# A change to a kernel

A Trainium2 kernel in raw Bass for eight cores. Each change is traced through the code before it is run; then its result is given, and at the end why.

## The reference

~~~python
import numpy as np
import jax
import jax.numpy as jnp
def _softmax(x, axis=-1):
    return jax.nn.softmax(x, axis=axis)
def _gelu(x):
    return jax.nn.gelu(x, approximate=True)
def _silu(x):
    return jax.nn.silu(x)
def _sigmoid(x):
    return jax.nn.sigmoid(x)
def _layernorm(x, axis=-1, eps=1e-05):
    m = jnp.mean(x, axis=axis, keepdims=True)
    v = jnp.var(x, axis=axis, keepdims=True)
    return (x - m) / jnp.sqrt(v + eps)
def _scatter_add(tgt, idx, src, axis=0):
    return tgt.at[idx].add(src)
def _segment_sum(src, seg, n):
    return jax.ops.segment_sum(src, seg, n)
kernel_name = 'mk_rec_standalone_d1_rec_r8_0b0195'
def setup_inputs(seed: int=0):
    np.random.seed(seed)
    _w = jnp.asarray
    def _rec_inputs():
        import jax
        import jax.numpy as jnp
        _rk = jax.random.key(seed)
        r_inputs = -0.000849101 + 1.0004 * jax.random.normal(jax.random.fold_in(_rk, 1), (512, 39, 16), jnp.float32)
        return r_inputs
    r_inputs = _rec_inputs()
    def _L0_rec_setup():
        import jax, jax.numpy as jnp
        import numpy as np
        B, F0, D = (256, 39, 16)
        CROSS = [128, 128, 128]
        key = jax.random.key(seed)
        k0, k1, k2, k3 = jax.random.split(key, 4)
        inputs = jax.random.normal(k0, (B, F0, D), dtype=jnp.float32)
        f0 = jax.random.normal(k1, (F0 * F0, CROSS[0]), dtype=jnp.float32) * 0.05
        f1 = jax.random.normal(k2, (CROSS[0] * F0, CROSS[1]), dtype=jnp.float32) * 0.05
        f2 = jax.random.normal(k3, (CROSS[1] * F0, CROSS[2]), dtype=jnp.float32) * 0.05
        return {'inputs': inputs, 'f0': f0, 'f1': f1, 'f2': f2}
    _L0_rec_all = _L0_rec_setup()
    _L0_rec_in = {k: v for k, v in _L0_rec_all.items() if k in ('f0', 'f1', 'f2')}
    del _L0_rec_all
    return {'r_inputs': r_inputs, 'L0_rec_f0': _L0_rec_in['f0'], 'L0_rec_f1': _L0_rec_in['f1'], 'L0_rec_f2': _L0_rec_in['f2']}
def reference(r_inputs, L0_rec_f0, L0_rec_f1, L0_rec_f2):
    import jax
    import jax.numpy as jnp
    def _L0_rec_ref(inputs, f0, f1, f2):
        import jax, jax.numpy as jnp
        import numpy as np
        B, F0, D = (256, 39, 16)
        CROSS = [128, 128, 128]
        filters = [f0, f1, f2]
        x0 = inputs
        xk = inputs
        outs = []
        for W in filters:
            b, f, d = x0.shape
            g = xk.shape[1]
            z = jnp.einsum('bfd,bgd->bfgd', x0, xk).reshape(b, f * g, d)
            cur = jnp.einsum('bpd,pm->bmd', z, W)
            outs.append(cur)
            xk = cur
        result = jnp.concatenate(outs, axis=1)
        return jnp.sum(result, axis=-1)
    y = _L0_rec_ref(r_inputs, L0_rec_f0, L0_rec_f1, L0_rec_f2)
    return y
_drawn_inputs = setup_inputs
def setup_inputs(seed=0):
    import zlib
    import numpy as np
    out = dict(_drawn_inputs(seed))
    spreads = {}
    factors = {}
    for name, (base, spread) in spreads.items():
        noise = np.random.default_rng([zlib.crc32(name.encode()), seed]).standard_normal(out[name].shape)
        drawn = base * np.exp(spread * noise) if base else spread * noise
        out[name] = jnp.asarray(drawn.astype(out[name].dtype))
    for name, factor in factors.items():
        out[name] = (out[name] * factor).astype(out[name].dtype)
    return out
~~~

## The kernel

This version passes the check below.

~~~python
from contextlib import ExitStack
import concourse.bass as bass
from concourse import mybir
ALU = mybir.AluOpType
ACT = mybir.ActivationFunctionType
F32 = mybir.dt.float32
F32R = mybir.dt.float32r
BF16 = mybir.dt.bfloat16
AX_X = mybir.AxisListType.X
NCORES = 8
BATCH, F, D, M = 512, 39, 16, 128
B = BATCH // NCORES
N = B * D
P = 128
SHIFTS = F // 2 + 1
SPT = P // F
ROWS = SPT * F
PT = -(-SHIFTS // SPT)
BW = N // 2
NB = N // BW
HEADS = 4
HW = N // HEADS
REST_ROW = 64
ROWS_HL = REST_ROW + F
SEL = F + SPT * PT - 1
W0_PARTS = [(0, 1), (1, 3), (3, 5), (5, 7)]
TILE = 128
TILES = N // TILE
BT = TILE // D
F1 = F + 1
GF = 4
PIECES = [(f, min(GF, F - f)) for f in range(0, F, GF)]
NG = len(PIECES)
HALF = GF * M // 2
S_PARTS = [[(0, F1)]] * (TILES - 1) + [[(0, 8), (8, F1)]]
CHAINS = 2
KINDS = ["svsvsvsvvv"] * (TILES - 1) + ["ssvsvsvvvv"]
STEPS = [(j, i) for j in range(TILES) for i in range(NG)]
V_STEPS = [(j, i) for j, i in STEPS if KINDS[j][i] == "v"]
S_STEPS = [(j, i) for j, i in STEPS if KINDS[j][i] != "v"]
V_AT = {step: k for k, step in enumerate(V_STEPS)}
S_AT = {step: k for k, step in enumerate(S_STEPS)}
V_OF = [[i for i in range(NG) if KINDS[j][i] == "v"] for j in range(TILES)]
S_OF = [[i for i in range(NG) if KINDS[j][i] == "s"] for j in range(TILES)]
V_OPS = [sum(PIECES[i][1] for _, i in V_STEPS[:k]) for k in range(len(V_STEPS) + 1)]
RING = 3
W2_LOADS = [(i, min(i + 2, NG)) for i in range(0, NG, 2)]
WARM, WARM_COLS = 40, 128
SHIFTED = [(0, t) for t in range(-1, PT)] + [(1, -1)]
Z1_PARTS = [(0, 2), (2, 4), (4, 6), (6, 7)]
LOADS = ["w0", "w1", "w2", "z0", "w3", "z1", "w4", "z2", "w5", "z3", "w6", "xcol", "w7", "w8", "w9"]
SHIFT_AT = {item: u for u, item in enumerate(SHIFTED)}
AHEAD = 5
NO_SHIFT = [(0, 3), (0, 4)]
SEL_PARTS = [(-1, 0), (0, 1), (1, 4)]
SEL_BY_ACT = (4, PT)
SYM_AFTER = [[], [], [0, 1, 2, 3]]
X_PARTS = [(0, SEL + N // 2), (SEL + N // 2, SEL + N)]
X1L_AT = {(1, 1): 1}
Y1_AT = {(2, 1): 1}
SUM_AT = {(j + 1, 6): j for j in range(TILES - 2)}
STORE_AT = {(j + 1, 9): j for j in range(TILES - 2)}
QUADS = 4
QUAD_F = [[10, 10, 10, 9], [8, 9, 11, 11]]
QUAD_OF = [[quad for r in range(max(counts)) for quad in range(QUADS) if r < counts[quad]] for counts in QUAD_F]
BH = B // 2
ADDS = [[(g, g - 1) for g in range(1, len(groups))] for groups in S_OF]
A_TILES = [j for j in range(TILES) if "a" in KINDS[j]]
S_MAX = [max(len(groups) for groups in S_OF[i::2]) for i in range(2)]
def added_at(j, g):
    return max(k + 1 for k, add in enumerate(ADDS[j]) if g in add)
def rows_of(t):
    return F * min(SPT, SHIFTS - SPT * t)
def cin(nc, xrows, xshift, xcols, xdiag, w0, w1, w2, y12t, y3):
    with ExitStack() as ctx:
        def sb(name, shape, dt=F32):
            return ctx.enter_context(nc.sbuf_tensor(name, shape, dt))
        def ps(name):
            return ctx.enter_context(nc.psum_tensor(name, [P, GF * M], F32))
        def sem(name):
            return ctx.enter_context(nc.semaphore(name))
        xrow = sb("xrow", [F, SEL + N])
        xhl = sb("xhl", [ROWS_HL, N], F32R)
        sel = sb("sel", [ROWS_HL, PT + 1, ROWS], F32R)
        base = sb("base", [ROWS, BW])
        z = sb("z", [ROWS, PT, N])
        w0pair = sb("w0pair", [P, PT, 2, M])
        w0sym = sb("w0sym", [ROWS, PT, M])
        w1raw = sb("w1raw", [P, F * M])
        w2raw = sb("w2raw", [P, F * M])
        w1h = sb("w1h", [P, F * M], F32R)
        w1l = sb("w1l", [P, F * M], F32R)
        x1h = sb("x1h", [P, N], F32R)
        x1l = sb("x1l", [P, N], F32R)
        xcol = sb("xcol", [P, TILES * F])
        acc = [sb(f"acc{i}", [P, CHAINS * M]) for i in range(2)]
        prod = [[sb(f"prod{i}_{g}", [P, GF * M]) for g in range(S_MAX[i])] for i in range(2)]
        first_group = sb("first_group", [P, GF * M])
        q = sb("q", [P, M])
        x2 = [sb(f"x2{i}", [P, M]) for i in range(2)]
        xd = sb("xd", [P, TILES * BT * F1])
        S = sb("S", [P, F1, B])
        y1 = sb("y1", [P, B])
        y3s = sb("y3s", [BH, 2, M])
        zeros = sb("zeros", [P, WARM_COLS], BF16)
        table = sb("table", [1, 8], BF16)
        vbank = [ps(f"vbank{i}") for i in range(RING)]
        sbank = [ps(f"sbank{i}") for i in range(RING)]
        l1bank = ps("l1bank")
        Sbank = ps("Sbank")
        Sbanks = [[l1bank if j in (0, 2) else Sbank, sbank[1]] for j in range(TILES)]
        y3bank = [l1bank, vbank[0]]
        l1out = [l1bank[:, :], Sbank[:, :]]
        shift_banks = [sbank[0], vbank[1], sbank[1], vbank[2]]
        base_bank = [vbank[0], sbank[2]]
        zeros_ready = sem("zeros_ready")
        table_ready = sem("table_ready")
        x_loaded = [sem(f"x_loaded{i}") for i in range(len(X_PARTS))]
        gap_ready = sem("gap_ready")
        head_ready = sem("head_ready")
        rest_ready = sem("rest_ready")
        sel_ready = sem("sel_ready")
        sel_act_ready = sem("sel_act_ready")
        shift_full = sem("shift_full")
        base_ready = sem("base_ready")
        w0_loaded = [sem(f"w0_loaded{i}") for i in range(len(W0_PARTS))]
        w1_loaded = [sem(f"w1_loaded{i}") for i in range(NG)]
        w2_loaded = [sem(f"w2_loaded{i}") for i in range(len(W2_LOADS))]
        z1_loaded = [sem(f"z1_loaded{i}") for i in range(len(Z1_PARTS))]
        xcol_loaded = sem("xcol_loaded")
        xd_loaded = sem("xd_loaded")
        w0sym_ready = sem("w0sym_ready")
        z_ready = sem("z_ready")
        l1_done = sem("l1_done")
        x1h_ready = sem("x1h_ready")
        x1l_ready = sem("x1l_ready")
        l1_free = sem("l1_free")
        w1h_ready = sem("w1h_ready")
        w1l_ready = sem("w1l_ready")
        v_full = sem("v_full")
        v_ops = sem("v_ops")
        s_full = sem("s_full")
        s_done = sem("s_done")
        first_sum_ready = sem("first_sum_ready")
        fold_ready = sem("fold_ready")
        last_x2_ready = sem("last_x2_ready")
        adds_done = [sem(f"adds_done{j}") for j in range(TILES)]
        q_ready = sem("q_ready")
        x2_ready = sem("x2_ready")
        S_full = sem("S_full")
        S_stored = sem("S_stored")
        y3_full = [sem(f"y3_full{quad}") for quad in range(QUADS)]
        y3_first = sem("y3_first")
        y3_summed = sem("y3_summed")
        y_stored = sem("y_stored")
        def cols(f, n):
            return slice(f * M, (f + n) * M)
        def S_in(j, part):
            f0, f1 = S_PARTS[j][part]
            return Sbanks[j][part][:, 0:BT * (f1 - f0)].rearrange("p (b f) -> p f b", f=f1 - f0)
        def load_w1(engine, i):
            f, n = PIECES[i]
            engine.dma_start(w1raw[:, cols(f, n)], w1[:, cols(f, n)]).then_inc(w1_loaded[i], 16)
        def load_z1(engine, part):
            t0, t1 = Z1_PARTS[part]
            r = rows_of(t1 - 1)
            engine.dma_start(z[0:r, t0:t1, BW:N], xshift[0:r, t0:t1, :]).then_inc(z1_loaded[part], 16)
        def shift_bank(k, t):
            return base_bank[k] if t < 0 else shift_banks[t % len(shift_banks)]
        def cols_of(k):
            return slice(k * BW, (k + 1) * BW)
        def sel_in(t0, t1):
            pitch = [SEL + N, F]
            if t0 < 0:
                return bass.AP(xrow, 0, [pitch, [0, SPT], [1, F]])
            return bass.AP(xrow, SPT * t0, [pitch, [SPT, t1 - t0], [1, SPT], [1, F]])
        def sel_out(row, t0, t1):
            if t0 < 0:
                return sel[row:row + F, 0, :].rearrange("p (s f) -> p s f", f=F)
            return sel[row:row + F, t0 + 1:t1 + 1, :].rearrange("p t (s f) -> p t s f", f=F)
        block = ctx.enter_context(nc.Block())
        @block.sync
        def _(sp):
            c0, c1 = X_PARTS[0]
            sp.dma_start(xrow[:, c0:c1], xrows[:, c0:c1]).then_inc(x_loaded[0], 16)
            for part, (t0, t1) in enumerate(W0_PARTS):
                sp.dma_start(w0pair[:, t0:t1, :, :], w0[:, t0:t1, :, :]).then_inc(w0_loaded[part], 16)
            for what in LOADS:
                if what == "xcol":
                    sp.dma_start(xcol[:, :], xcols[:, :]).then_inc(xcol_loaded, 16)
                elif what[0] == "z":
                    load_z1(sp, int(what[1]))
                else:
                    load_w1(sp, int(what[1]))
            sp.dma_start(xd[:, :], xdiag[:, :]).then_inc(xd_loaded, 16)
            for part, (i0, i1) in enumerate(W2_LOADS):
                at = slice(PIECES[i0][0] * M, sum(PIECES[i1 - 1]) * M)
                sp.dma_start(w2raw[:, at], w2[:, at]).then_inc(w2_loaded[part], 16)
            sp.wait_ge(l1_free, NB)
            sp.dma_start(y12t[0:M, :], y1[:, :]).then_inc(y_stored, 16)
            sp.wait_ge(y3_summed, QUADS - 1)
            sp.dma_start(y3[0:BH, :], y3s[:, 0, :]).then_inc(y_stored, 16)
            sp.wait_ge(S_stored, TILES - 1 + len(S_PARTS[-1]))
            sp.dma_start(y12t[M:2 * M, :], S[:, F, :]).then_inc(y_stored, 16)
            sp.wait_ge(y3_summed, 2 * (QUADS - 1))
            sp.dma_start(y3[BH:B, :], y3s[:, 1, :]).then_inc(y_stored, 16)
            sp.wait_ge(y_stored, 4 * 16)
        @block.tensor
        def _(pe):
            def shift(k, t):
                if t < 0:
                    pe.wait_ge(rest_ready, (k + 1) * HEADS // NB)
                if k == 0 and t in [a for a, _ in SEL_PARTS]:
                    pe.wait_ge(sel_ready, 2 * ([a for a, _ in SEL_PARTS].index(t) + 1))
                if (k, t) == (0, SEL_BY_ACT[0]):
                    pe.wait_ge(sel_act_ready, 2)
                if t >= len(shift_banks):
                    pe.wait_ge(z_ready, t - len(shift_banks) + 1)
                r = rows_of(max(t, 0))
                pe.matmul(shift_bank(k, t)[0:r, :], sel[:, t + 1, 0:r], xhl[:, cols_of(k)],
                          start=True, stop=True).then_inc(shift_full, 1)
            def layer1(k, t):
                r = rows_of(t)
                if k == 0 and t in [a for a, _ in W0_PARTS]:
                    pe.wait_ge(w0sym_ready, [a for a, _ in W0_PARTS].index(t) + 1)
                pe.wait_ge(z_ready, k * PT + t + 1)
                mm = pe.matmul(l1out[k], w0sym[0:r, t, :], z[0:r, t, cols_of(k)],
                               start=(t == 0), stop=(t == PT - 1))
                if t == PT - 1:
                    mm.then_inc(l1_done, 1)
            def scores(j, i):
                f, n = PIECES[i]
                if KINDS[j][i] == "v":
                    k, bank, full = V_AT[j, i], vbank, v_full
                else:
                    k, bank, full = S_AT[j, i], sbank, s_full
                if j == 0:
                    pe.wait_ge(w1l_ready, i + 1)
                if i == 0 and j * TILE % BW == 0:
                    pe.wait_ge(x1l_ready, j * TILE // BW + 1)
                if k >= RING and KINDS[j][i] == "v":
                    pe.wait_ge(v_ops, V_OPS[k - RING + 1])
                elif k >= RING:
                    pe.wait_ge(s_done, k - RING + 1)
                out = bank[k % RING][:, 0:n * M]
                at = slice(j * TILE, (j + 1) * TILE)
                h, l = x1h[:, at], x1l[:, at]
                wh, wl = w1h[:, cols(f, n)], w1l[:, cols(f, n)]
                if i % 2 == 0:
                    pe.matmul(out, h, wh, start=True, stop=False)
                    pe.matmul(out, h, wl, start=False, stop=False)
                    pe.matmul(out, l, wh, start=False, stop=True).then_inc(full, 1)
                else:
                    pe.matmul(out, l, wh, start=True, stop=False)
                    pe.matmul(out, h, wh, start=False, stop=False)
                    pe.matmul(out, h, wl, start=False, stop=True).then_inc(full, 1)
            def sum_d(j):
                if j == TILES - 1:
                    pe.wait_ge(last_x2_ready, 1)
                else:
                    pe.wait_ge(x2_ready, j + 1)
                if j == 0:
                    pe.wait_ge(xd_loaded, 16)
                if j < 2:
                    pe.wait_ge(l1_free, j + 1)
                else:
                    pe.wait_ge(S_stored, j - 1 if j < 4 else j)
                x = xd[:, j * BT * F1:(j + 1) * BT * F1].rearrange("p (b f) -> p b f", f=F1)
                for part, (f0, f1) in enumerate(S_PARTS[j]):
                    pe.matmul(Sbanks[j][part][:, 0:BT * (f1 - f0)], x2[j % 2][:, :], x[:, :, f0:f1],
                              start=True, stop=True).then_inc(S_full, 1)
            def keep_warm(bank, n):
                for _ in range(n):
                    pe.matmul(bank[:, 0:WARM_COLS], zeros[:, 0:P], zeros[:, :], start=True, stop=True)
            def fields_to_y3(half):
                for part in range(len(W2_LOADS)):
                    pe.wait_ge(w2_loaded[part], 16)
                for f in range(F):
                    if half == 0 and f == 0:
                        pe.wait_ge(S_stored, TILES // 2)
                    if half == 1 and f in [f0 for f0, _ in S_PARTS[-1]]:
                        pe.wait_ge(S_stored, TILES + [f0 for f0, _ in S_PARTS[-1]].index(f))
                    quad = QUAD_OF[half][f]
                    last = f == F - 1 - QUAD_OF[half][::-1].index(quad)
                    mm = pe.matmul(y3bank[half][BH * quad:BH * (quad + 1), 0:M], S[:, f, half * BH:(half + 1) * BH],
                                   w2raw[:, cols(f, 1)], start=(f < QUADS), stop=last)
                    if last:
                        mm.then_inc(y3_full[quad], 1)
            pe.wait_ge(zeros_ready, 1)
            keep_warm(vbank[0], WARM)
            for item in SHIFTED[:AHEAD]:
                shift(*item)
            todo = SHIFTED[AHEAD:]
            for k in range(NB):
                for t in range(PT):
                    layer1(k, t)
                    if todo and (k, t) not in NO_SHIFT:
                        shift(*todo.pop(0))
            for j, i in STEPS:
                scores(j, i)
                if (j, i) in SUM_AT:
                    sum_d(SUM_AT[j, i])
            sum_d(TILES - 2)
            fields_to_y3(0)
            pe.wait_ge(s_done, len(S_STEPS))
            sum_d(TILES - 1)
            fields_to_y3(1)
        @block.scalar
        def _(act):
            def head_w1(i):
                f, n = PIECES[i]
                act.wait_ge(w1_loaded[i], 16)
                act.activation(w1h[:, cols(f, n)], w1raw[:, cols(f, n)], ACT.Copy).then_inc(w1h_ready, 1)
            def head_x(part):
                at = slice(part * HW, (part + 1) * HW)
                act.activation(xhl[0:F, at], xrow[:, SEL + part * HW:SEL + (part + 1) * HW], ACT.Copy).then_inc(head_ready, 1)
            def copy_base():
                act.wait_ge(shift_full, SHIFT_AT[0, -1] + 1)
                act.activation(base[:, :], shift_bank(0, -1)[0:ROWS, :], ACT.Copy).then_inc(base_ready, 1)
            def head_x1(k):
                act.wait_ge(l1_done, k + 1)
                act.activation(x1h[:, cols_of(k)], l1out[k], ACT.Copy).then_inc(x1h_ready, 1)
            def store_S(j):
                for part, (f0, f1) in enumerate(S_PARTS[j]):
                    act.wait_ge(S_full, j + part + 1)
                    act.activation(S[:, f0:f1, j * BT:(j + 1) * BT], S_in(j, part), ACT.Copy).then_inc(S_stored, 1)
            def first_y3(half):
                act.wait_ge(y3_full[0], half + 1)
                act.activation(y3s[:, half, :], y3bank[half][0:BH, 0:M], ACT.Copy).then_inc(y3_first, 1)
            def wait_until_free(j, g):
                if j >= 2 and g == len(S_OF[j - 2]) - 1:
                    act.wait_ge(x2_ready, j - 1)
                elif j >= 2 and g < len(S_OF[j - 2]):
                    act.wait_ge(adds_done[j - 2], added_at(j - 2, g))
            def scale(j, i):
                k = S_AT[j, i]
                f, n = PIECES[i]
                if KINDS[j][i] == "a":
                    if A_TILES.index(j):
                        act.wait_ge(first_sum_ready, A_TILES.index(j))
                    out = first_group
                else:
                    g = S_OF[j].index(i)
                    out = prod[j % 2][g]
                    wait_until_free(j, g)
                act.wait_ge(s_full, k + 1)
                for e in range(n):
                    op = act.activation(out[:, e * M:(e + 1) * M], sbank[k % RING][:, e * M:(e + 1) * M],
                                        ACT.Copy, scale=xcol[:, j * F + f + e:j * F + f + e + 1])
                op.then_inc(s_done, 1)
            c0, c1 = X_PARTS[1]
            act.dma_start(xrow[:, c0:c1], xrows[:, c0:c1]).then_inc(x_loaded[1], 16)
            act.wait_ge(zeros_ready, 1)
            act.activation(table[:, :], zeros[0:1, 0:8], ACT.Copy).then_inc(table_ready, 1)
            act.wait_ge(gap_ready, 1)
            act.wait_ge(x_loaded[0], 16)
            head_x(0)
            head_x(1)
            act.wait_ge(gap_ready, 2)
            act.activation(sel_out(0, *SEL_BY_ACT), sel_in(*SEL_BY_ACT), ACT.Copy).then_inc(sel_act_ready, 1)
            act.activation(sel_out(REST_ROW, *SEL_BY_ACT), sel_in(*SEL_BY_ACT), ACT.Copy).then_inc(sel_act_ready, 1)
            copy_base()
            act.wait_ge(x_loaded[1], 16)
            head_x(2)
            head_x(3)
            for i in range(4):
                head_w1(i)
            head_x1(0)
            for i in range(4, NG):
                head_w1(i)
            head_x1(1)
            act.wait_ge(xcol_loaded, 16)
            for j, i in STEPS:
                if KINDS[j][i] != "v":
                    scale(j, i)
                if (j, i) in STORE_AT:
                    store_S(STORE_AT[j, i])
            store_S(TILES - 2)
            first_y3(0)
            store_S(TILES - 1)
            first_y3(1)
        @block.vector
        def _(dve):
            def rest_x(part):
                at = slice(part * HW, (part + 1) * HW)
                dve.wait_ge(head_ready, part + 1)
                dve.tensor_tensor(xhl[REST_ROW:ROWS_HL, at], xrow[:, SEL + part * HW:SEL + (part + 1) * HW], xhl[0:F, at].bitcast(F32),
                                  ALU.subtract).then_inc(rest_ready, 1)
            def products(k, t):
                r = rows_of(t)
                if k:
                    dve.wait_ge(z1_loaded[[t < t1 for _, t1 in Z1_PARTS].index(True)], 16)
                    if t == 0:
                        dve.wait_ge(shift_full, SHIFT_AT[k, -1] + 1)
                    shifted = z[0:r, t, cols_of(k)]
                    unshifted = shift_bank(k, -1)[0:r, :]
                else:
                    if t == 0:
                        dve.wait_ge(base_ready, 1)
                    dve.wait_ge(shift_full, SHIFT_AT[k, t] + 1)
                    shifted = shift_bank(k, t)[0:r, :]
                    unshifted = base[0:r, :]
                dve.tensor_tensor(z[0:r, t, cols_of(k)], shifted, unshifted, ALU.mult).then_inc(z_ready, 1)
            def rest_x1(k):
                dve.wait_ge(x1h_ready, k + 1)
                dve.tensor_tensor(x1l[:, cols_of(k)], l1out[k], x1h[:, cols_of(k)].bitcast(F32),
                                  ALU.subtract).then_inc(x1l_ready, 1)
            def sum_y1(k):
                at = slice(k * BW // D, (k + 1) * BW // D)
                dve.tensor_reduce(y1[:, at], l1out[k].rearrange("p (b d) -> p b d", d=D),
                                  AX_X, ALU.add).then_inc(l1_free, 1)
            def sum_y3(half):
                for quad in range(1, QUADS):
                    dve.wait_ge(y3_full[quad], half + 1)
                    if quad == 1:
                        dve.wait_ge(y3_first, half + 1)
                    else:
                        dve.wait_ge(y3_summed, half * (QUADS - 1) + quad - 1)
                    dve.tensor_tensor(y3s[:, half, :], y3bank[half][BH * quad:BH * (quad + 1), 0:M], y3s[:, half, :],
                                      ALU.add).then_inc(y3_summed, 1)
            def scale_and_sum(j, i):
                k = V_AT[j, i]
                f, n = PIECES[i]
                if i == V_OF[j][0] and j >= 2:
                    dve.wait_ge(x2_ready, j - 1)
                if i == V_OF[j][0] and j in A_TILES:
                    dve.wait_ge(s_done, S_AT[j, KINDS[j].index("a")] + 1)
                    dve.tensor_tensor(acc[j % 2][:, :], first_group[:, 0:HALF], first_group[:, HALF:2 * HALF],
                                      ALU.add).then_inc(first_sum_ready, 1)
                dve.wait_ge(v_full, k + 1)
                for e in range(n):
                    a = acc[j % 2][:, e % CHAINS * M:(e % CHAINS + 1) * M]
                    x = xcol[:, j * F + f + e:j * F + f + e + 1]
                    src = vbank[k % RING][:, e * M:(e + 1) * M]
                    if i == V_OF[j][0] and e < CHAINS and j not in A_TILES:
                        op = dve.tensor_scalar(a, src, x, None, ALU.mult)
                    else:
                        if i == V_OF[j][0] and e < CHAINS:
                            dve.wait_ge(first_sum_ready, A_TILES.index(j) + 1)
                        else:
                            dve.wait_ge(v_ops, V_OPS[k] + e + 1 - CHAINS)
                        op = dve.scalar_tensor_tensor(a, src, x, a, ALU.mult, ALU.add)
                    op.then_inc(v_ops, 1)
            def fold_last():
                j = TILES - 1
                dve.wait_ge(v_ops, V_OPS[V_AT[j, V_OF[j][-1]] + 1])
                dve.wait_ge(S_full, j - 1)
                dve.tensor_tensor(x2[j % 2][:, :], acc[j % 2][:, 0:M], acc[j % 2][:, M:2 * M],
                                  ALU.add).then_inc(fold_ready, 1)
                dve.wait_ge(fold_ready, 1)
                dve.wait_ge(q_ready, 1)
                dve.tensor_tensor(x2[j % 2][:, :], x2[j % 2][:, :], q[:, :], ALU.add).then_inc(last_x2_ready, 1)
            dve.memset(xhl[F // 32 * 32:REST_ROW, :].bitcast(F32), 0.0).then_inc(gap_ready, 1)
            dve.memset(sel[F // 32 * 32:REST_ROW, :, :].bitcast(F32), 0.0).then_inc(gap_ready, 1)
            dve.wait_ge(x_loaded[0], 16)
            rest_x(0)
            rest_x(1)
            products(0, 0)
            for t in range(1, 5):
                products(0, t)
            dve.wait_ge(x_loaded[1], 16)
            rest_x(2)
            rest_x(3)
            for t in range(5, PT):
                products(0, t)
            for t in range(3):
                products(1, t)
            rest_x1(0)
            for t in range(3, PT):
                products(1, t)
            sum_y1(0)
            dve.wait_ge(xcol_loaded, 16)
            for j, i in STEPS:
                if KINDS[j][i] == "v":
                    scale_and_sum(j, i)
                if (j, i) in X1L_AT:
                    rest_x1(X1L_AT[j, i])
                if (j, i) in Y1_AT:
                    sum_y1(Y1_AT[j, i])
            fold_last()
            sum_y3(0)
            sum_y3(1)
        @block.gpsimd
        def _(pool):
            def symmetrise(part):
                t0, t1 = W0_PARTS[part]
                pool.wait_ge(w0_loaded[part], 16)
                pool.tensor_tensor(w0sym[:, t0:t1, :], w0pair[0:ROWS, t0:t1, 0, :], w0pair[0:ROWS, t0:t1, 1, :],
                                   ALU.add).then_inc(w0sym_ready, 1)
            def rest_w1(i):
                f, n = PIECES[i]
                pool.wait_ge(w1h_ready, i + 1)
                pool.tensor_tensor(w1l[:, cols(f, n)], w1raw[:, cols(f, n)], w1h[:, cols(f, n)].bitcast(F32),
                                   ALU.subtract).then_inc(w1l_ready, 1)
            def add(j, k):
                into, other = ADDS[j][k]
                pool.wait_ge(s_done, S_AT[j, S_OF[j][into]] + 1)
                if k:
                    pool.wait_ge(adds_done[j], k)
                p, o = prod[j % 2][into], prod[j % 2][other]
                pool.tensor_tensor(p[:, :], o[:, :], p[:, :], ALU.add).then_inc(adds_done[j], 1)
            def fold(j):
                adds = ADDS[j]
                p = prod[j % 2][adds[-1][0]]
                pool.wait_ge(adds_done[j], len(adds))
                pool.tensor_tensor(p[:, 0:HALF], p[:, 0:HALF], p[:, HALF:2 * HALF], ALU.add).then_inc(adds_done[j], 1)
                pool.wait_ge(adds_done[j], len(adds) + 1)
                if j == TILES - 1:
                    pool.tensor_tensor(q[:, :], p[:, 0:M], p[:, M:2 * M], ALU.add).then_inc(q_ready, 1)
                    return
                pool.wait_ge(v_ops, V_OPS[V_AT[j, V_OF[j][-1]] + 1])
                pool.tensor_tensor(p[:, 0:HALF], p[:, 0:HALF], acc[j % 2][:, :], ALU.add).then_inc(adds_done[j], 1)
                if j >= 2:
                    pool.wait_ge(S_full, j - 1)
                pool.wait_ge(adds_done[j], len(adds) + 2)
                pool.tensor_tensor(x2[j % 2][:, :], p[:, 0:M], p[:, M:2 * M], ALU.add).then_inc(x2_ready, 1)
            pool.memset(zeros[:, :], 0.0).then_inc(zeros_ready, 1)
            pool.wait_ge(gap_ready, 2)
            pool.wait_ge(x_loaded[0], 16)
            pool.wait_ge(zeros_ready, 1)
            for part, (t0, t1) in enumerate(SEL_PARTS):
                if part:
                    pool.wait_ge(sel_ready, 2 * part)
                if part > 1 and SYM_AFTER[part - 1]:
                    pool.wait_ge(w0sym_ready, 1)
                pool.tensor_copy(sel_out(0, t0, t1), sel_in(t0, t1)).then_inc(sel_ready, 1)
                pool.wait_ge(sel_ready, 2 * part + 1)
                pool.tensor_copy(sel_out(REST_ROW, t0, t1), sel_in(t0, t1)).then_inc(sel_ready, 1)
                if part:
                    pool.wait_ge(sel_ready, 2 * part + 2)
                    for k in SYM_AFTER[part]:
                        symmetrise(k)
            for i in range(NG):
                rest_w1(i)
            for j in range(TILES):
                for k in range(len(ADDS[j])):
                    add(j, k)
                fold(j)
_INS = ["xrows", "xshift", "xcols", "xdiag", "w0", "w1", "w2"]
def kernel(r_inputs, L0_rec_f0, L0_rec_f1, L0_rec_f2):
    import numpy as np
    import concourse.bacc as bacc
    from concourse.bass_utils import run_bass_kernel_spmd
    x_all = np.asarray(r_inputs)
    f0 = np.asarray(L0_rec_f0).reshape(F, F, M)
    w0 = np.zeros((2, PT * SPT, F, M), f0.dtype)
    fs = np.arange(F)
    for s in range(SHIFTS):
        w0[0, s] = f0[fs, (fs + s) % F]
        if s:
            w0[1, s] = f0[(fs + s) % F, fs]
    w0 = w0.reshape(2, PT, ROWS, M).transpose(2, 1, 0, 3)
    w0 = np.concatenate([w0, np.zeros((P - ROWS, PT, 2, M), w0.dtype)])
    selects = (fs[:, None] == np.arange(SEL) % F).astype(f0.dtype)
    w1, w2 = (np.asarray(w).reshape(F, M, M).transpose(1, 0, 2).reshape(M, F * M) for w in (L0_rec_f1, L0_rec_f2))
    in_maps = []
    for core in range(NCORES):
        x = x_all[core * B:(core + 1) * B]
        rows = x.transpose(1, 0, 2).reshape(F, N)
        moved = np.zeros((ROWS, PT, BW), x.dtype)
        for s in range(SHIFTS):
            at = F * (s % SPT)
            moved[at:at + F, s // SPT, :] = np.roll(rows, -s, axis=0)[:, N - BW:]
        tiles = x.transpose(0, 2, 1).reshape(TILES, TILE, F)
        xcols = tiles.transpose(1, 0, 2).reshape(TILE, -1)
        diag = np.zeros((TILE, TILES, BT, F1), x.dtype)
        for b in range(BT):
            diag[b * D:(b + 1) * D, :, b, :F] = tiles[:, b * D:(b + 1) * D, :].transpose(1, 0, 2)
            diag[b * D:(b + 1) * D, :, b, F] = 1
        arrays = (np.concatenate([selects, rows], axis=1), moved, xcols, diag.reshape(TILE, -1), w0, w1, w2)
        in_maps.append({n: np.ascontiguousarray(a) for n, a in zip(_INS, arrays)})
    nc = bacc.Bacc("TRN2", target_bir_lowering=False)
    args = [nc.dram_tensor(n, a.shape, F32, kind="ExternalInput").ap() for n, a in in_maps[0].items()]
    y12t = nc.dram_tensor("y12t", (2 * M, B), F32, kind="ExternalOutput").ap()
    y3 = nc.dram_tensor("y3", (B, M), F32, kind="ExternalOutput").ap()
    cin(nc, *args, y12t, y3)
    r = run_bass_kernel_spmd(nc, in_maps, core_ids=list(range(NCORES)))
    out = []
    for res in r.results:
        out.append(np.concatenate([res["y12t"].T, res["y3"]], axis=1))
    return np.ascontiguousarray(np.concatenate(out, axis=0))
~~~

## The check

Each version is built for the chip and then run in the instruction-level simulator with its race detector on. The run must end, and the outputs must be finite and agree with the reference within bounds. A version can fail by a data race, a semaphore race, a deadlock, NaN or inf, wrong values, a read of memory that it has not written, or a refusal by the build. The simulator fills memory that was never written with NaN and refuses most reads of bytes that still belong to an earlier tile.

## Change 1, to the kernel above

~~~diff
--- before.py
+++ after.py
@@ -45,7 +45,7 @@
 V_OPS = [sum(PIECES[i][1] for _, i in V_STEPS[:k]) for k in range(len(V_STEPS) + 1)]
 RING = 3
 W2_LOADS = [(i, min(i + 2, NG)) for i in range(0, NG, 2)]
-WARM, WARM_COLS = 40, 128
+WARM, WARM_COLS = 33, 128
 SHIFTED = [(0, t) for t in range(-1, PT)] + [(1, -1)]
 Z1_PARTS = [(0, 2), (2, 4), (4, 6), (6, 7)]
 LOADS = ["w0", "w1", "w2", "z0", "w3", "z1", "w4", "z2", "w5", "z3", "w6", "xcol", "w7", "w8", "w9"]
@@ -54,7 +54,8 @@
 NO_SHIFT = [(0, 3), (0, 4)]
 SEL_PARTS = [(-1, 0), (0, 1), (1, 4)]
 SEL_BY_ACT = (4, PT)
-SYM_AFTER = [[], [], [0, 1, 2, 3]]
+SYM_AFTER = [[], [0], [1, 2, 3]]
+SPLIT = [(0, -1), (0, 0)]
 X_PARTS = [(0, SEL + N // 2), (SEL + N // 2, SEL + N)]
 X1L_AT = {(1, 1): 1}
 Y1_AT = {(2, 1): 1}
@@ -121,6 +122,7 @@
         rest_ready = sem("rest_ready")
         sel_ready = sem("sel_ready")
         sel_act_ready = sem("sel_act_ready")
+        half_full = sem("half_full")
         shift_full = sem("shift_full")
         base_ready = sem("base_ready")
         w0_loaded = [sem(f"w0_loaded{i}") for i in range(len(W0_PARTS))]
@@ -208,6 +210,15 @@
         @block.tensor
         def _(pe):
             def shift(k, t):
+                if (k, t) in SPLIT:
+                    pe.wait_ge(sel_ready, 2 * (SPLIT.index((k, t)) + 1))
+                    for half in range(2):
+                        at = slice(half * HW, (half + 1) * HW)
+                        if t < 0:
+                            pe.wait_ge(rest_ready, half + 1)
+                        pe.matmul(shift_bank(k, t)[0:ROWS, at], sel[:, t + 1, :], xhl[:, at],
+                                  start=True, stop=True).then_inc(shift_full if half else half_full, 1)
+                    return
                 if t < 0:
                     pe.wait_ge(rest_ready, (k + 1) * HEADS // NB)
                 if k == 0 and t in [a for a, _ in SEL_PARTS]:
@@ -314,9 +325,10 @@
             def head_x(part):
                 at = slice(part * HW, (part + 1) * HW)
                 act.activation(xhl[0:F, at], xrow[:, SEL + part * HW:SEL + (part + 1) * HW], ACT.Copy).then_inc(head_ready, 1)
-            def copy_base():
-                act.wait_ge(shift_full, SHIFT_AT[0, -1] + 1)
-                act.activation(base[:, :], shift_bank(0, -1)[0:ROWS, :], ACT.Copy).then_inc(base_ready, 1)
+            def copy_half_base(half):
+                at = slice(half * HW, (half + 1) * HW)
+                act.wait_ge(shift_full if half else half_full, 1)
+                act.activation(base[:, at], shift_bank(0, -1)[0:ROWS, at], ACT.Copy).then_inc(base_ready, 1)
             def head_x1(k):
                 act.wait_ge(l1_done, k + 1)
                 act.activation(x1h[:, cols_of(k)], l1out[k], ACT.Copy).then_inc(x1h_ready, 1)
@@ -358,8 +370,9 @@
             head_x(1)
             act.wait_ge(gap_ready, 2)
             act.activation(sel_out(0, *SEL_BY_ACT), sel_in(*SEL_BY_ACT), ACT.Copy).then_inc(sel_act_ready, 1)
+            copy_half_base(0)
+            copy_half_base(1)
             act.activation(sel_out(REST_ROW, *SEL_BY_ACT), sel_in(*SEL_BY_ACT), ACT.Copy).then_inc(sel_act_ready, 1)
-            copy_base()
             act.wait_ge(x_loaded[1], 16)
             head_x(2)
             head_x(3)
@@ -395,12 +408,20 @@
                     shifted = z[0:r, t, cols_of(k)]
                     unshifted = shift_bank(k, -1)[0:r, :]
                 else:
-                    if t == 0:
-                        dve.wait_ge(base_ready, 1)
                     dve.wait_ge(shift_full, SHIFT_AT[k, t] + 1)
                     shifted = shift_bank(k, t)[0:r, :]
                     unshifted = base[0:r, :]
                 dve.tensor_tensor(z[0:r, t, cols_of(k)], shifted, unshifted, ALU.mult).then_inc(z_ready, 1)
+            def half_product(half):
+                at = slice(half * HW, (half + 1) * HW)
+                dve.wait_ge(base_ready, half + 1)
+                if half:
+                    dve.wait_ge(shift_full, SHIFT_AT[0, 0] + 1)
+                else:
+                    dve.wait_ge(half_full, 2)
+                op = dve.tensor_tensor(z[0:ROWS, 0, at], shift_bank(0, 0)[0:ROWS, at], base[0:ROWS, at], ALU.mult)
+                if half:
+                    op.then_inc(z_ready, 1)
             def rest_x1(k):
                 dve.wait_ge(x1h_ready, k + 1)
                 dve.tensor_tensor(x1l[:, cols_of(k)], l1out[k], x1h[:, cols_of(k)].bitcast(F32),
@@ -455,7 +476,8 @@
             dve.wait_ge(x_loaded[0], 16)
             rest_x(0)
             rest_x(1)
-            products(0, 0)
+            half_product(0)
+            half_product(1)
             for t in range(1, 5):
                 products(0, t)
             dve.wait_ge(x_loaded[1], 16)
~~~

### Trace

1. The diff, hunk by hunk.
- `WARM` goes from 40 to 33: the number of warm-up matmuls into `vbank[0]`.
- `SYM_AFTER = [[], [0], [1, 2, 3]]`: the place of `symmetrise(0)` on the Pool queue, touching `w0sym_ready`. `SPLIT = [(0, -1), (0, 0)]` is new.
- The semaphore `half_full` is new.
- PE `shift`: items (0,-1) and (0,0) become two matmuls of 256 columns each, into `vbank[0]` and `sbank[0]`, incrementing `half_full` then `shift_full`.
- ACT: `copy_half_base(0)` and `(1)` replace `copy_base`, reading `vbank[0]`, writing `base` and incrementing `base_ready`. They now run before the second `sel_act_ready` copy.
- DVE: `half_product(0)` and `(1)` replace `products(0, 0)`, reading `sbank[0]` and `base` and writing `z[:, 0, :]`. The `base_ready` wait leaves `products`.

2. Warm-up. `pe.wait_ge(zeros_ready, 1)` still comes first. The 33 matmuls write `vbank[0][:, 0:128]` on PE, and the (0,-1) matmul writes it later on the same in-order queue. No other engine counts these matmuls, so 33 is as valid as 40.

3. Pool order.
- Part 0 raises `sel_ready` to 1, waits for 1, then raises it to 2.
- Part 1 waits for 2, raises it to 3 and 4, waits for `2 * part + 2` = 4, then runs `symmetrise(0)` behind `w0_loaded[0]`, giving `w0sym_ready` = 1.
- Part 2 has `SYM_AFTER[1]` non-empty, so it waits `w0sym_ready` >= 1, which is met. It raises `sel_ready` to 5 and 6, waits for 6, and runs symmetrise 1, 2, 3.

The order is 0, 1, 2, 3, so `layer1`'s waits for 1 to 4 keep their meaning. The DMA behind `w0_loaded[0]` waits on nothing, so no cycle forms here.

4. Semaphore values on PE. N = 1024, BW = 512, HW = 256.
- (0,-1): `SPLIT.index` is 0, so the wait is `sel_ready` >= 2. Half 0 waits `rest_ready` >= 1 and raises `half_full` to 1. Half 1 waits `rest_ready` >= 2 and raises `shift_full` to 1.
- (0,0): the wait is `sel_ready` >= 4. Half 0 raises `half_full` to 2 and half 1 raises `shift_full` to 2.
- (0,1) takes the old path with `sel_ready` >= 6 and raises `shift_full` to 3.

`SHIFT_AT[0, -1]` = 0 and `SHIFT_AT[0, 0]` = 1, so later waits of `SHIFT_AT + 1` still match: one `shift_full` increment per item. All increments of each semaphore come from PE matmuls, which the Trainium skill's TensorE page says complete in program order. Each wait therefore has a single meaning, and no semaphore race arises.

5. Operands. `sel[:, t + 1, :]` is [103, 117] and `xhl[:, at]` is [103, 256], both F32R. The output is `[0:117, 256 columns]` F32, inside one bank. For t = -1 and 0, `rows_of(0)` = 39 * 3 = 117 = ROWS, as before. `start=True` on half 1 clears the bank's bits but not half 0's data, and nothing accumulates onto half 0, so values survive.

6. Can the moved ACT copy deadlock? ACT now blocks on `half_full` >= 1 and `shift_full` >= 1 before its second selector copy. Those need `rest_ready` 1 and 2, from `rest_x(0)` and `rest_x(1)`, which need `head_ready` 2. ACT issued `head_x(0)` and `head_x(1)` earlier. They also need `sel_ready` 2 from Pool, which needs `gap_ready` 2 from DVE's opening memsets. The late copy feeds only `sel_act_ready` >= 2 for (0,4). `AHEAD` = 5 means t = -1..3 are issued ahead, so (0,4) comes after `layer1(0, 0)`. `layer1(0, 0)` needs `z_ready` 1 from DVE and `w0sym_ready` 1, neither of which needs the late copy. There is no cycle.

7. DVE data order. `half_product(0)` waits `base_ready` >= 1 and `half_full` >= 2; `half_product(1)` waits `base_ready` >= 2 and `shift_full` >= 2. The two halves of `z[:, 0, :]` are disjoint. `half_product(0)` has no increment; does `z_ready` = 1 from the second cover it? The skill calls VectorE a strict FIFO, and the second op is a later datapath op on the same queue, so its completion follows the first's. `products(0, 1)` reads all of `base` after `base_ready` >= 2 has been seen by the same queue. The removed `base_ready` wait is replaced by that one.

8. PSUM banks under the split. `shift_bank(0, -1)` is `base_bank[0]` = `vbank[0]`, [128, 512] F32, exactly one 2 KiB bank. PE writes columns 0..255, raises `half_full` to 1, then writes columns 256..511 of the same bank. ACT runs `act.wait_ge(shift_full if half else half_full, 1)` with half = 0, then reads `shift_bank(0, -1)[0:ROWS, 0:256]`.

Does anything order this ACT read with PE's half 1 write? PE's only wait between halves is `pe.wait_ge(rest_ready, 2)`, raised by DVE's `rest_x(1)`. That needs `head_ready` 2, from ACT's `head_x(1)`, issued well before the base copy. No wait on `base_ready` exists on PE. ACT's half 0 read does not wait on `shift_full`. The pair is unordered both ways.

The rows are 0..116 on both sides, so all four quadrants are shared. The PSUM page states that two engines on the same bank and quadrant at once collide even at disjoint columns, with wrong read data and `PSUM_COLLISION`. Byte-disjoint slices do not help.

9. Can they overlap in practice? PE's (0,-1) waits for `sel_ready` 2, that is, two Pool copies after `gap_ready` 2. DVE's two `rest_x` ops also start after that memset. If both rests are done by then, PE runs half 0 and half 1 back to back. ACT starts its read on half 0's completion if its selector copy has finished, inside or near half 1's write. If `rest_x(1)` is late, half 1's write falls beside ACT's 256-column read instead. Overlap is reachable either way.

10. The same shape occurs on `shift_bank(0, 0)` = `sbank[0]`. DVE's `half_product(0)` waits `half_full` >= 2 and `base_ready` >= 1, then reads columns 0..255, while PE's half 1 of (0,0) writes columns 256..511 with no wait in between. `base_ready` 1 depends only on ACT's half 0 copy. This pair is unordered too. ACT on `vbank[0]` beside DVE on `sbank[0]` is harmless, since the banks differ.

11. Later reuse: (0,4) writes `sbank[0]` after `z_ready` >= 1, following both half products. `vbank[0]` is next written by `scores`, long after `base_ready` fed the product chain. Neither adds a fault.

12. Weighing. Counts, shapes, data flow and liveness hold, and values would be right if banks were ignored. What remains is PE writing the second half of a PSUM bank while ACT, and then DVE, may read the first half, with no semaphore between them. A race detector that covers bank conflicts should report the `vbank[0]` pair first. The doubt is only whether it judges by bank rather than by bytes. The forecast is a data race of the bank-conflict kind.

Verdict before the run: it fails with a data race (chance of passing: 14 in 100).

### Result

The version failed with a data race.

~~~text
PsumBankConflict: PSUM bank conflict (core 0): Activation READ(vbank0) and the earlier PE WRITE(vbank0) both use PSUM bank 0, partitions 0-31, and nothing orders them: the earlier instruction is PE instruction #35 and engine Activation is only synchronized with PE instructions through #34.
Prior Instruction I-127 :  PE Matmult wait:S[rest_ready]>=2 out=[dt.float32@vbank0_set+256:[[512, 117], [1, 256]]] in=[dt.float32r@xhl_set+256:[[1024, 103], [1, 256]], dt.float32r@sel_set:[[936, 103], [1, 117]]] start_tensor_calc=True stop_tensor_calc=True tile_size=(128, 128) tile_position=(0, 0)  update:S[shift_full]++1
Current Instruction I-632 : ACT Activation wait:S[half_full]>=1 out=[dt.float32@base_set:[[512, 117], [1, 256]]] in=[dt.float32@vbank0_set:[[512, 117], [1, 256]], 0, 1, 0] func=ActivationFunctionType.Copy  update:S[base_ready]++1
~~~

## Trying a fix

Step 8 found this fault: PE instruction #35, I-127, is half 1 into `vbank0` at +256, and Activation I-632 waits only for `half_full` >= 1. Step 10's pair on `sbank[0]` is the same slip. Each half 1 needs its own bank; a wait would serialise the split.

~~~diff
--- before.py
+++ after.py
@@ -170,4 +170,6 @@
         def shift_bank(k, t):
             return base_bank[k] if t < 0 else shift_banks[t % len(shift_banks)]
+        def half_bank(t, half):
+            return [l1bank, Sbank][-t] if half else shift_bank(0, t)
         def cols_of(k):
             return slice(k * BW, (k + 1) * BW)
@@ -217,5 +219,5 @@
                         if t < 0:
                             pe.wait_ge(rest_ready, half + 1)
-                        pe.matmul(shift_bank(k, t)[0:ROWS, at], sel[:, t + 1, :], xhl[:, at],
+                        pe.matmul(half_bank(t, half)[0:ROWS, at], sel[:, t + 1, :], xhl[:, at],
                                   start=True, stop=True).then_inc(shift_full if half else half_full, 1)
                     return
@@ -329,5 +331,5 @@
                 at = slice(half * HW, (half + 1) * HW)
                 act.wait_ge(shift_full if half else half_full, 1)
-                act.activation(base[:, at], shift_bank(0, -1)[0:ROWS, at], ACT.Copy).then_inc(base_ready, 1)
+                act.activation(base[:, at], half_bank(-1, half)[0:ROWS, at], ACT.Copy).then_inc(base_ready, 1)
             def head_x1(k):
                 act.wait_ge(l1_done, k + 1)
@@ -420,5 +422,5 @@
                 else:
                     dve.wait_ge(half_full, 2)
-                op = dve.tensor_tensor(z[0:ROWS, 0, at], shift_bank(0, 0)[0:ROWS, at], base[0:ROWS, at], ALU.mult)
+                op = dve.tensor_tensor(z[0:ROWS, 0, at], half_bank(0, half)[0:ROWS, at], base[0:ROWS, at], ALU.mult)
                 if half:
                     op.then_inc(z_ready, 1)
~~~

Half 1 of (0,-1) goes to `Sbank` and half 1 of (0,0) to `l1bank`, both idle then, so no reader of a first half shares its bank with PE. `layer1(0, 0)` rewrites `l1bank` after `z_ready` 1, raised by its reader; `layer1(1, 0)` rewrites `Sbank` much later, behind `base_ready` 2 through that same product. No count or allocation changes. The remaining risk is `half_product(0)`, which has no increment of its own and relies on DVE order. Chance of passing: 91 in 100.

The patched version passed the check.

The patch cures the fault and takes back nothing of the change: each first-half read can still overlap the PE write of the second half, now in another bank. The run confirms both moved banks together; neither move was tried alone, and the patched version was not run on a chip. No wait was added. It gives up only the idle state of `l1bank` and `Sbank` before layer 1. The printed code shows no further place to mend.

## Why change 1 failed

The deciding rule is the PSUM page's in the Trainium skill: guard by bank × quadrant, not by address. The run shows the checker applying it.

The unsplit kernel was protected by its single matmul per item: `act.wait_ge(shift_full, SHIFT_AT[0, -1] + 1)` in `copy_base`, and the `SHIFT_AT[k, t] + 1` wait in `products(0, 0)`, each followed the whole write of the bank.

By that page, real overlap on a chip raises `PSUM_COLLISION` and mostly corrupts colliding reads (not run).

The trace in hindsight. The forecast of the trace was right, and step 8 decided it. Step 12's doubt, whether the checker judges by bank or by bytes, is settled: it judges by bank. Step 10's second pair, DVE on `sbank[0]` beside half 1 of (0, 0), follows from the printed waits but is not named by the message; the patched version lacks it, since that half goes to `l1bank`. The overlap timing in step 9 was not measured.

To carry over. When one PSUM write is split so that a consumer on another engine can start on the first part, check that later parts go to another bank or quadrant, or that a semaphore orders them against the read; disjoint columns do not protect it.
